# A change to a kernel

A Trainium2 kernel in raw Bass. Each change is traced through the code before it is run; then its result is given, and at the end why.

## The inputs

The reference program's inputs, by name, type and shape:

~~~text
x: float32 [8, 512, 256]
ctx_1024: float32 [8, 64, 256]
mask_Bx1x1xS2_ff0: float32 [8, 1, 1, 64]
L0_xattn_wq: float32 [256, 256]
L0_xattn_bq: float32 [256]
L0_xattn_wk: float32 [256, 256]
L0_xattn_bk: float32 [256]
L0_xattn_wv: float32 [256, 256]
L0_xattn_bv: float32 [256]
L0_xattn_wo: float32 [256, 256]
L0_xattn_bo: float32 [256]
L0_ffn_w_router: float32 [256]
L0_ffn_w_block: float32 [256, 256]
L1_xattn_Wq: float32 [256, 256]
L1_xattn_bq: float32 [256]
L1_xattn_Wk: float32 [256, 256]
L1_xattn_bk: float32 [256]
L1_xattn_Wv: float32 [256, 256]
L1_xattn_bv: float32 [256]
L1_xattn_Wo: float32 [256, 256]
L1_xattn_bo: float32 [256]
L1_ffn_gate_w: float32 [8, 256]
L1_ffn_gate_up_proj: float32 [8, 2048, 256]
L1_ffn_down_proj: float32 [8, 256, 1024]
~~~

## The kernel

This version passes the check below. Parts that the changes do not touch are left out, as marked.

~~~python
from contextlib import ExitStack
import numpy as np
import concourse.bass as bass
from concourse import mybir
P = 128
B, S, D = 8, 512, 256
SK = 64
H, DH = 16, 16
T = B * S
# ... lines 10 to 15 stand in the diff
NG = NPAIR // GP
KEEP = int(S * 0.75)
E, F = 8, 1024
FC = F // P
TOPK = 2
TT = 256
MINT = 2
PAD = TT
CAP = T + MINT * TT
NTMAX = T * TOPK // TT + MINT * E
ROW = D + E + 1
NEG = -1.0e9
EPS = 1e-5
SCALE = float(DH) ** -0.5
# ... lines 30 to 36 stand in the diff
def build(nc, x_in, ctxT_in, maskr_in, maskc_in, w_in, bcol_in, bv_in, bo_in, wb_in, wr_in, gate_in, gu_in, dn_in,
          const_in, sel_in, tok_in, pad_in, zero_in, out):
    f32, f32r, bf16, i32 = mybir.dt.float32, mybir.dt.float32r, mybir.dt.bfloat16, mybir.dt.int32
    ALU, ACT, AX = mybir.AluOpType, mybir.ActivationFunctionType, mybir.AxisListType
    slots = nc.dram_tensor("slots", [E * CAP, ROW], f32).ap()
    ctx = ExitStack()
    ds = bass.ds
    NB2 = 2 * B
# ... lines 45 to 48 left out
    def asf(ap):
        return ap.bitcast(f32)
    with ctx:
        bank = [ctx.enter_context(nc.psum_tensor(f"bank{i}", [P, 512], f32)) for i in range(8)]
        ident = sb("ident", [P, P], f32)
        bounds = sb("bounds", [1, E + 1 + E], i32)
        w_lay, k_lay = [None, None], [None, None]
        with ExitStack() as early:
            w_lay[0] = [sb(f"w0{p}", [P, 4, KD, D], f32r, early) for p in "hl"]
            k_lay[0] = [sb(f"k0{p}", [P, KD, B * SK], f32r, early) for p in "hl"]
        graw = sb("graw", [P, KD, 2 * F], f32)
        draw = sb("draw", [P, FC, D], f32)
        att = ExitStack()
        with att:
            a = lambda name, shape, dt, c=att: sb(name, shape, dt, c)
            x = a("x", [P, T // P, D], f32)
            const = a("const", [P, C_N], f32)
            tokid = a("tokid", [P, T // P], i32)
            sel = a("sel", [P, (NPAIR + 1) * P], f32r)
            mrow = sel[:, NPAIR * P:]
            trib = a("trib", [P, P], bf16)
            oneb = a("oneb", [P, P], bf16)
            epst = a("epst", [P, 1], f32)
            w_lay[1] = [a(f"w1{p}", [P, 4, KD, D], f32r) for p in "hl"]
# ... lines 73 to 79 stand in the diff
            mkc = a("mkc", [P, B], f32)
            mkb = [a(f"mkb{p}", [P, 1], f32) for p in range(2)]
            xn = a("xn", [P, TJ, D], f32)
            x2 = [a(f"x2{p}", [P, TJ, ROW], f32) for p in range(2)]
# ... lines 84 to 90 stand in the diff
            wrh = a("wrh", [P, KD, P], f32r)
            wrl = a("wrl", [P, KD, P], f32r)
            gt = a("gt", [P, KD, E], f32)
            keep = a("keep", [P, 2, TJ], f32)
            sc = a("sc", [P, TJ, 1], f32)
            lg = a("lg", [P, TJ, E], f32)
            m1 = a("m1", [P, TJ], f32)
            rank = a("rank", [P, TJ, E], f32)
            pick = a("pick", [P, TJ, E], f32)
            pickb = a("pickb", [P, TJ, E], bf16)
            es = a("es", [P, TJ, E], f32)
            ex = a("ex", [P, TJ, E], f32)
# ... lines 103 to 109 stand in the diff
            ci = a("ci", [P, 2, E + 1], i32)
            with ExitStack() as raw:
                craw = a("craw", [P, KD * B * 2 * SK], f32, raw)
                wraw = [a(f"wraw{l}", [P, 4, KD, D], f32, raw) for l in range(2)]
                selraw = a("selraw", [P, (NPAIR + 1) * P], f32, raw)
                mraw = a("mraw", [P, B * SK], f32, raw)
# ... lines 116 to 118 left out
            pr = a("pr", [P, NPAIR, S], f32)
            rec = a("rec", [P, 2, TJ, 2 * GP], f32)
            cf = a("cf", [P, TJ, D], f32)
            ch = a("ch", [P, KD, S], f32r)
            cl = a("cl", [P, KD, S], f32r)
            with ExitStack() as routing:
# ... lines 125 to 130 stand in the diff
            cmp2 = a("cmp2", [P, TJ, P], bf16)
            with ExitStack() as cx:
                chi = a("chi", [P, KD * B * 2 * SK], f32r, cx)
# ... lines 134 to 146 stand in the diff
            scattered = [g.scattered0, g.scattered1]
            block = att.enter_context(nc.Block())
            def pipeline(eng, step):
                def loop(n0, layer, side):
                    with eng.Fori(0, 2) as i:
                        for par in range(2):
                            step(i * 2 + (n0 + par), par, layer, layer, layer, side, side)
                step(0, 0, 0, 0, 0, None, None)
                step(1, 1, 0, 0, 0, "ffn", None)
                loop(2, 0, "ffn")
                step(6, 0, 0, 0, 1, "ffn", "ffn")
                step(7, 1, 0, 1, 1, "ffn", "ffn")
                step(8, 0, 1, 1, 1, "ffn", "ffn")
                step(9, 1, 1, 1, 1, "moe", "ffn")
                loop(10, 1, "moe")
                step(14, 0, 1, 1, None, "moe", "moe")
                step(15, 1, 1, None, None, "moe", "moe")
            def tiles(n, layer, j=0, w=TJ):
# ... lines 165 to 170 stand in the diff
                eng.wait_ge(g.bounds_ok, 1)
                with eng.Fori(0, E // 2) as e:
                    r = eng.value_load(bounds[0:1, ds(e * 2 + (E + 1 + half), 1)], min_val=0, max_val=E * CAP - PAD)
                    eng.dma_start(slots[ds(r, PAD), :], pad_in[0:PAD, :]).then_inc(g.pads, 16)
            @block.sync
            def _(sp):
                sp.dma_start(wraw[0][:], w_in[0]).then_inc(g.w0_in, 16)
                sp.dma_start(bcol[:], bcol_in).then_inc(g.w0_in, 16)
                for b in range(2):
                    sp.dma_start(x[:, b * TJ:(b + 1) * TJ, :],
                                 x_in[b * S:(b + 1) * S, :].rearrange("(t p) d -> p t d", p=P)).then_inc(g.x0_in, 16)
                sp.dma_start(wraw[1][:], w_in[1]).then_inc(g.w2_in, 16)
                sp.dma_start(wbraw[:], wb_in).then_inc(g.w1_in, 16)
                sp.dma_start(wrraw[:], wr_in).then_inc(g.w1_in, 16)
                sp.dma_start(bo[:], bo_in).then_inc(g.w1_in, 16)
                sp.dma_start(gt[:], gate_in).then_inc(g.w1_in, 16)
                sp.dma_start(tokid[:], tok_in).then_inc(g.w1_in, 16)
                for b in range(2, B):
                    sp.dma_start(x[:, b * TJ:(b + 1) * TJ, :],
                                 x_in[b * S:(b + 1) * S, :].rearrange("(t p) d -> p t d", p=P)).then_inc(g.x_in, 16)
# ... lines 191 to 204 stand in the diff
            def _(pool):
                pool.memset(mm[:].bitcast(i32), 0)
                pool.memset(mkr[:].bitcast(i32), 0)
                pool.memset(mx[:], 0.0)
                pool.memset(oneb[:], 1.0)
                pool.memset(epst[:], EPS).then_inc(g.pool_ready, 1)
                def keys(n, par, layer):
                    if isinstance(n, int) and n == 0:
                        pool.wait_ge(g.k_lo, 2 * KD)
                        pool.wait_ge(g.v_done, 2 * B)
# ... lines 215 to 228 stand in the diff
                                       v_lay[layer][:, ds(n - layer * B, 1), :, :].rearrange("p o a d -> p (o a) d").unsqueeze(2).to_broadcast([P, NPAIR, 2, DH]),
                                       const[:, C_HALF:C_HALF + 2].unsqueeze(1).unsqueeze(3).to_broadcast([P, NPAIR, 2, DH]),
                                       ALU.mult).then_inc(g.kblk, 1)
                def update(m, par):
                    xb, n2 = x[:, tiles(m, 0), :], x2[par][:, :, 0:D]
                    pool.wait_ge(g.keep_ok, m + 1)
                    pool.wait_ge(g.gelu, m * 2 + 2)
                    pool.tensor_tensor(n2, n2, keep[:, 1, :].unsqueeze(2).to_broadcast([P, TJ, D]), ALU.mult).then_inc(g.x_skip1, 1)
                    pool.tensor_tensor(gl[:], gl[:], keep[:, 0, :].unsqueeze(2).to_broadcast([P, TJ, D]), ALU.mult).then_inc(g.x_skip1, 1)
                    pool.wait_ge(g.x_skip1, m * 2 + 1)
                    pool.sem_inc(g.passed_p, 1)
                    pool.tensor_tensor(xb, xb, n2, ALU.add).then_inc(g.x_skip, 1)
                    pool.wait_ge(g.x_skip, m + 1)
                    pool.sem_inc(g.passed_p, 1)
                    pool.tensor_tensor(xb, xb, gl[:], ALU.add).then_inc(g.ffn_x, 1)
                def add_bo(n, layer):
                    pool.wait_ge(g.xn_ready, n + 1)
                    xb = x[:, tiles(n, layer), :]
                    pool.sem_inc(g.passed_p, 1)
                    pool.tensor_tensor(xb, xb, bo[:, layer, :].unsqueeze(1).to_broadcast([P, TJ, D]), ALU.add).then_inc(g.x_bo, 1)
                def scatter(m, par):
                    pool.wait_ge(g.slot_ok, m - (B - 1))
                    pool.wait_ge(g.xrow_ok, m - (B - 1))
                    pool.sem_inc(g.passed_p, 1)
                    for kk in range(TOPK):
# ... lines 254 to 256 left out
                    pool.wait_ge(scattered[par], (m - (B + par)) * (TOPK * TJ * 8) + TOPK * TJ * 16)
                    pool.sem_inc(g.rows_left, 1)
# ... lines 259 to 264 left out
                def step(n, par, cur, nxt, nn, side, prev):
                    if nxt is not None:
                        keys(n + 1, 1 - par, nxt)
                    if prev == "ffn":
                        update(n - 2, par)
                    if prev == "moe":
                        pool.wait_ge(g.padded, E * 16)
                        scatter(n - 2, par)
                    if nn is not None:
                        add_bo(n + 2, nn)
# ... lines 275 to 278 left out
            def _(act):
                act.preload_act_table_set("natural_log_exp_and_others")
                act.dma_start(craw[:], ctxT_in).then_inc(g.w0_in, 16)
                act.dma_start(const[:], const_in).then_inc(g.const_in, 16)
# ... lines 283 to 287 left out
                def rstd(c, t):
                    act.wait_ge(g.stats, c + 1)
                    act.activation(rs[:, 0, t], mv[:, t, 1], ACT.Ln, bias=epst[:, 0:1]).then_inc(g.ln_act, 1)
                    act.wait_ge(g.ln_act, c + 1)
                    act.activation(rs[:, 1, t], rs[:, 0, t], ACT.Exp, scale=-0.5).then_inc(g.rstd_act, 1)
                def normed(n, c, layer, t0=0):
                    act.wait_ge(g.rstd, c + 1)
                    act.sem_inc(g.passed_a, 1)
                    for j in range(TJ):
                        ins = act.activation(xn[:, j, :], xt(n, layer, j), ACT.Identity, bias=rs[:, 4, t0 + j:t0 + j + 1],
                                             scale=rs[:, 3, t0 + j:t0 + j + 1])
                    ins.then_inc(g.xn_ready, 1)
                def normed2(m, par, side, c, first):
                    act.wait_ge(g.rstd, c + 1)
                    if side == "moe":
# ... lines 303 to 306 left out
                    act.sem_inc(g.passed_a, 1)
                    for j in range(TJ):
                        t = slice(TJ + j, TJ + j + 1)
                        ins = act.activation(x2[par][:, j, 0:D], xt(m, layer_of(side), j), ACT.Identity, bias=rs[:, 4, t], scale=rs[:, 3, t])
# ... lines 311 to 315 left out
                def x2T_hi(m, side):
                    if side == "moe":
                        act.wait_ge(g.ffn_x, B)
                    for c in range(KD):
                        act.wait_ge(g.x2T_ps, m * KD + (c + 1))
                        act.activation(xh[:, c, :] if side == "ffn" else x2T[:, c, :], bank[4 + c][:], ACT.Copy).then_inc(g.x2T_hi, 1)
# ... lines 322 to 328 stand in the diff
                def exps(n, par, layer, pairs):
                    for p in pairs:
                        act.wait_ge(g.st_ps, n * NPAIR + (p + 1))
                        act.activation(pr[:, p, :], bank[4 + p % 2][:], ACT.Exp, scale=SCALE,
                                       bias=mkb[par][:, 0:1] if layer else 0.0).then_inc(g.exp_done, 1)
                def ctx_hi(n):
                    for c in range(KD):
                        act.wait_ge(g.cT_ps, n * KD + (c + 1))
                        act.activation(ch[:, c, :], bank[6 + c][:], ACT.Copy).then_inc(g.ctx_hi, 1)
                def gelu(m, first):
                    if not first:
                        act.wait_ge(g.ffn_x, m)
                    for i, u in enumerate((1, 0)):
# ... lines 342 to 357 left out
                rstd(0, slice(0, 2 * TJ))
                normed(0, 0, 0)
                for layer in range(2):
# ... lines 361 to 366 left out
                    for c in range(KD):
                        act.wait_ge(g.kv_ps, layer * (KD + B) + c + 1)
                        act.activation(k_lay[layer][0][:, c, :], bank[c][:], ACT.Identity,
                                       bias=bcol[:, layer, 1, c:c + 1]).then_inc(g.k_hi, 1)
# ... lines 371 to 374 left out
                act.sem_inc(g.exp_done, 2)
                act.wait_ge(g.mask_ready, 1)
                def step(n, par, cur, nxt, nn, side, prev):
                    exps(n, par, cur, (0, 1))
                    if nxt is not None:
                        xT(n + 1)
                    exps(n, par, cur, (2, 3))
                    rstd(n + 1, slice(0 if nn is not None else TJ, 2 * TJ if side else TJ))
                    if nxt is not None:
                        q_hi(n + 1, 1 - par, nxt)
                    if prev == "moe":
                        ex_(n - 2)
                    exps(n, par, cur, (4, 5))
                    exps(n, par, cur, (6, 7))
                    if side:
                        normed2(n - 1, 1 - par, side, n + 1, prev != side or isinstance(n, int) and n == 2)
                    if nn is not None:
                        normed(n + 2, n + 1, nn)
                    if side:
                        x2T_hi(n - 1, side)
                    ctx_hi(n)
                    if nxt is not None:
                        m_hi(n + 1)
                    if side == "ffn":
                        srow_copy(n - 1)
                        gelu(n - 1, prev is None)
                pipeline(act, step)
                rstd(NB2 + 1, slice(TJ, 2 * TJ))
                ex_(NB2 - 2)
                normed2(NB2 - 1, 1, "moe", NB2 + 1, False)
                x2T_hi(NB2 - 1, "moe")
                ex_(NB2 - 1)
# ... lines 407 to 418 stand in the diff
                def wts(layer, i, cols=slice(None)):
                    return [[w_lay[layer][p][:, i, k, cols] for k in range(KD)] for p in range(2)]
                def transposes(src, b0, done):
                    for c in range(KD):
                        for j in range(TJ):
                            ins = pe.transpose(bank[b0 + c][:, j * P:(j + 1) * P], src[:, j, c * P:(c + 1) * P], ident[:])
# ... lines 425 to 431 left out
                def q_proj(n, layer):
                    pe.wait_ge(g.xT_lo, n * KD + KD)
                    for c in range(KD):
                        wh, wl = wts(layer, 0, slice(c * P, (c + 1) * P))
                        three(bank[c][:], wh, wl, chunks(xh), chunks(xl)).then_inc(g.q_ps, 1)
                def maxima(n, par, layer, units):
# ... lines 438 to 461 stand in the diff
                        pe.matmul(bank[4 + p % 2][:], sel[:, p * P:(p + 1) * P], mm[:], start=False, stop=True).then_inc(g.st_ps, 1)
                def values(n, par, i):
                    pe.wait_ge(g.exp_done, n * NPAIR + (GP * (i + 1) + 2))
                    if i >= 2:
                        pe.wait_ge(g.ctx_f, n * NG + (i - 1))
                    W = 2 * (DH + 1)
# ... lines 468 to 472 left out
                    ins.then_inc(g.pv_ps, 1)
                def ctx_T(n):
                    pe.wait_ge(g.ctx_f, n * NG + NG)
                    transposes(cf, 6, g.cT_ps)
                def out_proj(n, layer):
                    pe.wait_ge(g.ctx_lo, n * KD + KD)
                    wh, wl = wts(layer, 3)
                    for u in range(2):
                        for t in range(2):
                            j = slice((2 * u + t) * P, (2 * u + t + 1) * P)
                            ins = three(bank[u][:, t * D:(t + 1) * D], chunks(ch, j), chunks(cl, j), wh, wl)
                        ins.then_inc(g.o_ps, 1)
                def ffn_mm(m):
                    for u in (1, 0):
                        if u == 0:
                            pe.wait_ge(g.srow, m + 1)
                        for t in range(2):
                            j = slice((2 * u + t) * P, (2 * u + t + 1) * P)
                            ins = three(bank[2 + u][:, t * D:(t + 1) * D], chunks(xh, j), chunks(xl, j), chunks(wbh), chunks(wbl))
                        ins.then_inc(g.f_ps, 1)
                def router(m):
                    pe.wait_ge(g.x2T_lo, m * KD + KD)
                    three(bank[2][:], chunks(wrh), chunks(wrl), chunks(xh), chunks(xl)).then_inc(g.srow_ps, 1)
# ... lines 496 to 524 left out
                for layer in range(2):
# ... lines 526 to 528 left out
                    cview = lambda t: [t[:, k * B * 2 * SK:(k + 1) * B * 2 * SK].rearrange("p (b r s) -> p b r s", r=2, s=SK)[:, :, 0, :] for k in range(KD)]
                    for c in range(KD):
                        wh, wl = wts(layer, 1, slice(c * P, (c + 1) * P))
                        three(bank[c][:], wh, wl, cview(chi), cview(clo)).then_inc(g.kv_ps, 1)
                    wh, wl = wts(layer, 2)
                    for b in range(B):
                        if layer or b >= 4:
                            pe.wait_ge(g.v_done, layer * B + b - 3)
                        dup = lambda t: [t[:, (k * B + b) * 2 * SK:(k * B + b + 1) * 2 * SK] for k in range(KD)]
                        three(bank[4 + b % 4][:, 0:D], dup(chi), dup(clo), wh, wl).then_inc(g.kv_ps, 1)
# ... lines 539 to 546 stand in the diff
                def step(n, par, cur, nxt, nn, side, prev):
                    pe.wait_ge(g.q_lo, n * KD + KD)
                    scores(n, par, (0, 1))
                    pe.wait_ge(g.x_new, n * 2 + 1)
                    if nxt is not None:
                        tr(n + 1)
                    scores(n, par, (2, 3))
                    if prev == "ffn":
                        pe.wait_ge(g.score, n - 1)
                    values(n, par, 0)
                    if nxt is not None:
                        q_proj(n + 1, nxt)
                    scores(n, par, (4, 5))
                    values(n, par, 1)
                    if prev == "ffn":
                        count(n - 2)
                    if prev == "moe":
# ... lines 564 to 571 stand in the diff
                            pe.wait_ge(g.slot_read, n - B - 1)
                        maxima(n + 1, 1 - par, nxt, (0, 1))
                    values(n, par, 2)
                    if nxt is not None:
                        maxima(n + 1, 1 - par, nxt, (2, 3))
                    values(n, par, 3)
                    if nxt is not None:
                        maxima(n + 1, 1 - par, nxt, (4, 5))
                    if side:
                        tr2(n - 1, 1 - par)
                    if nxt is not None:
                        maxima(n + 1, 1 - par, nxt, (6, 7))
                    if side == "moe" and nxt is None:
                        gates(n - 1)
                    ctx_T(n)
                    if nxt is not None:
                        maxima_T(n + 1)
                        pe.wait_ge(g.q_lo, (n + 1) * KD + KD)
                    out_proj(n, cur)
                    if side and nxt is not None:
                        pe.wait_ge(g.m_lo, n + 2)
                    if side == "ffn":
# ... lines 594 to 596 left out
                    if side == "moe" and nxt is not None:
                        gates(n - 1)
                pipeline(pe, step)
                positions(NB2 - 2)
                tr2(NB2 - 1, 1)
# ... lines 602 to 605 left out
            def _(v):
                tri8 = const[:, C_TRI8:C_TRI8 + E * E].rearrange("p (e f) -> p e f", f=E)
                NROUTE = 13
                def stats(c, groups):
# ... lines 610 to 614 left out
                    v.sem_inc(g.passed_v, 1)
# ... lines 616 to 619 left out
                def newton(c, t):
                    v.wait_ge(g.rstd_act, c + 1)
                    v.tensor_tensor(rs[:, 2, t], rs[:, 1, t], rs[:, 1, t], ALU.mult).then_inc(g.newton, 1)
                    v.wait_ge(g.newton, c * 4 + 1)
                    v.scalar_tensor_tensor(rs[:, 2, t], mv[:, t, 1], EPS, rs[:, 2, t], ALU.add, ALU.mult).then_inc(g.newton, 1)
                    v.wait_ge(g.newton, c * 4 + 2)
                    v.tensor_scalar(rs[:, 2, t], rs[:, 2, t], -0.5, 1.5, ALU.mult, ALU.add).then_inc(g.newton, 1)
                    v.wait_ge(g.newton, c * 4 + 3)
                    v.tensor_tensor(rs[:, 3, t], rs[:, 1, t], rs[:, 2, t], ALU.mult).then_inc(g.newton, 1)
                    v.wait_ge(g.newton, c * 4 + 4)
                    v.scalar_tensor_tensor(rs[:, 4, t], mv[:, t, 0], -1.0, rs[:, 3, t], ALU.mult, ALU.mult).then_inc(g.rstd, 1)
                def lo(b0, hi, low, src, i, done):
                    for c in range(KD):
                        v.wait_ge(src, i * KD + (c + 1))
                        v.tensor_tensor(low[:, c, :], bank[b0 + c][:], asf(hi[:, c, :]), ALU.subtract).then_inc(done, 1)
# ... lines 635 to 642 stand in the diff
                        v.wait_ge(g.s_ps, n * TJ * KD + (u + 1))
                        v.tensor_reduce(mx[:, j, c * HH:(c + 1) * HH], bank[2 + c][:].rearrange("p (h k) -> p h k", k=SK),
# ... lines 645 to 651 stand in the diff
                                           ALU.mult, ALU.subtract).then_inc(g.m_lo, 1)
                def ctx_f(n, i):
                    v.wait_ge(g.pv_ps, n * NG + (i + 1))
                    o = bank[6 + i % 2][:, 0:TJ * GP * 2 * (DH + 1)].rearrange("p (t h c) -> p t h c", h=2 * GP, c=DH + 1)
                    v.reciprocal(rec[:, i % 2, :, :], o[:, :, :, DH]).then_inc(g.rec_done, 1)
                    v.wait_ge(g.rec_done, n * NG + (i + 1))
                    w = 2 * GP * DH
                    v.tensor_tensor(cf[:, :, i * w:(i + 1) * w].rearrange("p t (h c) -> p t h c", c=DH), o[:, :, :, 0:DH],
                                    rec[:, i % 2, :, :].unsqueeze(3).to_broadcast([P, TJ, 2 * GP, DH]), ALU.mult).then_inc(g.ctx_f, 1)
                def x_up(n, layer):
                    v.wait_ge(g.x_bo, n + 1)
                    for u in range(2):
                        v.wait_ge(g.o_ps, n * 2 + (u + 1))
                        xb = x[:, tiles(n, layer, 2 * u, 2), :]
                        v.tensor_tensor(xb, bank[u][:].rearrange("p (t d) -> p t d", t=2), xb, ALU.add).then_inc(g.x_new, 1)
# ... lines 667 to 669 left out
                def compare(m):
                    v.wait_ge(g.score, m + 1)
                    for j in range(TJ):
                        w = (j + 1) * P
                        v.tensor_scalar(cmp1[:, j, 0:w], srow[:, 0:w], sc[:, j, :], None, ALU.is_lt)
                        if j < TJ - 1:
                            v.tensor_scalar(cmp1[:, j, w:S], srow[:, w:S], sc[:, j, :], None, ALU.is_le)
                        ins = v.scalar_tensor_tensor(cmp2[:, j, :], srow[:, w - P:w], sc[:, j, :],
                                                     const[:, C_TRI:C_TRI + P], ALU.is_equal, ALU.mult)
# ... lines 679 to 686 left out
                def gating(m, par):
# ... lines 688 to 690 left out
                    v.tensor_tensor(es[:], lg[:], m1[:].unsqueeze(2).to_broadcast([P, TJ, E]), ALU.subtract).then_inc(g.lg_sb, 1)
# ... lines 692 to 698 left out
                    v.tensor_scalar(pickb[:], rank[:], float(TOPK), None, ALU.is_lt).then_inc(g.sel_b, 1)
                    dep(v.tensor_scalar(pick[:], rank[:], float(TOPK), None, ALU.is_lt), m, 7)
                def weights(m, par):
# ... lines 702 to 706 left out
                    v.tensor_copy(x2[par][:, :, D + E].bitcast(i32), tokid[:, tiles(m, 1)]).then_inc(g.xrow_ok, 1)
                def slots_of(m, par):
# ... lines 709 to 711 left out
                    v.tensor_tensor(run[:], run[:], bank[3][:, TJ * E:(TJ + 1) * E], ALU.add).then_inc(g.slot_read, 1)
# ... lines 713 to 717 left out
                v.sem_inc(g.x_new, 1)
                v.sem_inc(g.max_done, 2)
                v.sem_inc(g.rows_left, 2)
# ... lines 721 to 723 left out
                v.tensor_tensor(w_lay[0][1][:], wraw[0][:], asf(w_lay[0][0][:]), ALU.subtract).then_inc(g.w_lo, 1)
# ... lines 725 to 731 left out
                v.tensor_copy(run[:], const[:, C_BASE:C_BASE + E]).then_inc(g.v_ready, 1)
                v.wait_ge(g.w_hi, 2)
                v.tensor_tensor(w_lay[1][1][:], wraw[1][:], asf(w_lay[1][0][:]), ALU.subtract).then_inc(g.w_lo, 1)
                for layer in range(2):
                    for c in range(KD):
                        v.wait_ge(g.k_hi, layer * KD + c + 1)
                        v.scalar_tensor_tensor(k_lay[layer][1][:, c, :], bank[c][:], bcol[:, layer, 1, c:c + 1],
                                               asf(k_lay[layer][0][:, c, :]), ALU.add, ALU.subtract).then_inc(g.k_lo, 1)
# ... lines 740 to 752 left out
                v.tensor_scalar(mkc[:], mkc[:], NEG, None, ALU.mult).then_inc(g.setup, 1)
                v.wait_ge(g.setup, 1)
                for r in (0, 32):
                    last = v.tensor_copy(mkr[r:r + 1, :], mraw[r:r + 1, :])
                last.then_inc(g.setup, 1)
                v.wait_ge(g.setup, 2)
                v.tensor_tensor(mkr[32:33, :], mraw[32:33, :], asf(mkr[32:33, :]), ALU.subtract).then_inc(g.mask_ready, 1)
# ... lines 760 to 763 left out
                def step(n, par, cur, nxt, nn, side, prev):
                    if side:
                        v.wait_ge(g.x_new, n * 2 + 1)
                    stats(n + 1, ([(n + 2, nn, 0)] if nn is not None else []) + ([(n - 1, layer_of(side), TJ)] if side else []))
                    if prev == "ffn":
                        score(n - 2)
                    if nxt is not None:
                        lo(0, xh, xl, g.xT_hi, n + 1, g.xT_lo)
                    newton(n + 1, slice(0 if nn is not None else TJ, 2 * TJ if side else TJ))
                    ctx_f(n, 0)
                    if prev == "ffn":
                        compare(n - 2)
                    if prev == "moe":
                        gating(n - 2, par)
                    if nxt is not None:
                        q_lo(n + 1, 1 - par, nxt)
                    ctx_f(n, 1)
                    if prev == "ffn":
                        keeps(n - 2)
                    if prev == "moe":
                        slots_of(n - 2, par)
                        weights(n - 2, par)
                    if nxt is not None:
                        maxes(n + 1, (0, 1))
                    ctx_f(n, 2)
                    if nxt is not None:
                        maxes(n + 1, (2, 3))
                    ctx_f(n, 3)
                    if nxt is not None:
                        maxes(n + 1, (4, 5, 6, 7))
                        maxes_twice(n + 1)
                    if side == "moe" and nxt is None:
                        gating(n - 1, 1 - par)
                    lo(6, ch, cl, g.ctx_hi, n, g.ctx_lo)
                    if nxt is not None:
                        m_lo(n + 1)
                    if side == "ffn":
                        lo(4, xh, xl, g.x2T_hi, n - 1, g.x2T_lo)
                    x_up(n, cur)
                pipeline(v, step)
                v.wait_ge(g.x_new, NB2 * 2 + 1)
# ... lines 805 to 830 left out
        moe(nc, sb, sem, bank, ident, bounds, graw, draw, g.graw_in, scattered, g.pads, slots, gu_in, dn_in, out)
def moe(nc, sb, sem, bank, ident, bounds, graw, draw, graw_in, scattered, pads, slots, gu_in, dn_in, out):
    f32, f32r, i32 = mybir.dt.float32, mybir.dt.float32r, mybir.dt.int32
    ALU, ACT = mybir.AluOpType, mybir.ActivationFunctionType
    ds = bass.ds
# ... lines 836 to 838 left out
    with ExitStack() as m:
# ... lines 840 to 858 left out
        def experts(eng, tile):
            def expert(e, par, more):
                lo = eng.value_load(bounds[0:1, ds(e, 1)], min_val=0, max_val=NTMAX - MINT)
                hi = eng.value_load(bounds[0:1, ds(e + 1, 1)], min_val=MINT, max_val=NTMAX)
# ... lines 863 to 871 left out
        def _(sp):
            for s in scattered:
                sp.wait_ge(s, B // 2 * TOPK * TJ * 16)
            sp.wait_ge(pads, E * 16)
            def tile(t, e, lo, par, more):
                sp.wait_ge(g.x_read, t + 1)
                row = nc.s_assert_within(e * CAP + (t - lo) * TT, 0, E * CAP - TT,
                                         skip_runtime_bounds_check_because="an expert has at most CAP / TT tiles")
                sp.dma_start(xs[:], slots[ds(row, TT), :].rearrange("(s p) r -> p s r", p=P)).then_inc(g.x_in, 16)
            experts(sp, tile)
            last = sp.value_load(bounds[0:1, E:E + 1], min_val=MINT, max_val=NTMAX)
            sp.wait_ge(g.x_read, last + 1)
            sp.dma_start(xs[:], slots[0:TT, :].rearrange("(s p) r -> p s r", p=P)).then_inc(g.x_in, 16)
        @block.gpsimd
        def _(pool):
            pool.sem_inc(g.y_free, 1)
            last = pool.value_load(bounds[0:1, E:E + 1], min_val=MINT, max_val=NTMAX)
            with pool.Fori(0, last) as t:
                pool.wait_ge(g.y_ok, t + 2)
                pool.sem_inc(g.passed, 1)
                for s in range(SJ):
                    pool.indirect_dma_start(out, bass.IndirectOffsetOnAxis(ap=tk[:, s, :], axis=0),
                                            y[:, s, :], None, compute_op=ALU.add).then_inc(g.added, 16)
                pool.wait_ge(g.added, t * (SJ * 16) + SJ * 16)
                pool.sem_inc(g.y_free, 1)
        @block.scalar
        def _(act):
            def piece(c, par):
                act.activation(inner(gw[par][0], c), inner(graw, c), ACT.Copy)
                act.activation(dw[par][0][:, c, :], draw[:, c, :], ACT.Copy).then_inc(g.w_hi, 1)
            def load(e):
                act.dma_start(graw[:], gu_in[ds(e, 1)].rearrange("o p k f -> p (o k) f")).then_inc(g.w_in, 16)
                act.dma_start(draw[:], dn_in[ds(e, 1)].rearrange("o p k f -> p (o k) f")).then_inc(g.w_in, 16)
# ... lines 905 to 930 left out
            act.wait_ge(graw_in, 32)
# ... lines 932 to 934 left out
            act.dma_start(graw[:], gu_in[1]).then_inc(g.w_in, 16)
            act.dma_start(draw[:], dn_in[1]).then_inc(g.w_in, 16)
# ... lines 937 to 977 left out
        def _(v):
            v.sem_inc(g.x_read, 1)
            v.sem_inc(g.y_ok, 1)
            v.sem_inc(g.h_f, NB)
            def piece(n, c, par):
                v.wait_ge(g.w_hi, n + (c + 1))
                v.tensor_tensor(inner(gw[par][1], c), inner(graw, c), inner(gw[par][0], c).bitcast(f32), ALU.subtract)
                v.tensor_tensor(dw[par][1][:, c, :], draw[:, c, :], dw[par][0][:, c, :].bitcast(f32), ALU.subtract).then_inc(g.w_lo, 1)
            def xT(t):
                v.wait_ge(g.xT_hi, t + 1)
                v.tensor_tensor(xl[:], bank[0][:], xh[:].bitcast(f32), ALU.subtract).then_inc(g.xT_lo, 1)
                v.tensor_copy(meta[0][:], xs[:, :, D:ROW]).then_inc(g.x_read, 1)
            def h_f(t, f):
                v.wait_ge(g.silu, t * FC + (f + 1))
                v.tensor_tensor(hf[f % 4][:], bank[2 + f % NB][:, TT:2 * TT], sg[f % 2][:], ALU.mult).then_inc(g.h_f, 1)
            def h_lo(t, f):
                v.wait_ge(g.h_hi, t * FC + (f + 1))
                v.tensor_tensor(hl[:, f, :], hf[f % 4][:], hh[:, f, :].bitcast(f32), ALU.subtract).then_inc(g.h_lo, 1)
            def tile(t, e, lo, par, more):
# ... lines 997 to 1012 left out
                v.tensor_copy(wt[:], meta[1][:, :, ds(e, 1)]).then_inc(g.wt_ok, 1)
                v.wait_ge(g.wt_ok, t + 1)
                v.wait_ge(g.y_ps, t + 1)
                for s in range(SJ):
                    ins = v.tensor_scalar(y[:, s, :], bank[6][:, s * D:(s + 1) * D], wt[:, s, :], None, ALU.mult)
                ins.then_inc(g.y_ok, 1)
            for c in range(FC):
                piece(0, c, 0)
            xT(0)
            experts(v, tile)
def _constants():
    c = np.zeros((P, C_N), np.float32)
# ... lines 1025 to 1031 stand in the diff
        if r % 32 < H:
            n, h = (r % 32) // 2, (r % 32) % 2
            sel[r, n, h * SK:(h + 1) * SK] = 1
    sel[0, NPAIR] = sel[32, NPAIR] = 1
    e = np.arange(E + 1)
    c[:, C_TRI8:C_TRI8 + (E + 1) * E] = (np.arange(E)[None, :] < e[:, None]).reshape(1, -1)
    c[:, C_BASE:C_BASE + E] = np.arange(E) * CAP
    tok = (np.arange(T // P)[None, :] * P + p[:, None]).astype(np.int32)
    pad = np.zeros((MINT * TT, ROW), np.float32)
    pad[:, ROW - 1] = (T + np.arange(MINT * TT)).astype(np.int32).view(np.float32)
    return c, sel.reshape(P, -1), tok, pad, np.zeros((MINT * TT, D), np.float32)
def kernel(**inputs):
    import concourse.bacc as bacc
    from concourse.bass_utils import run_bass_kernel_spmd
    i = {k: np.asarray(v) for k, v in inputs.items()}
    def rows(w):
        return np.ascontiguousarray(w.reshape(-1, P, w.shape[-1]).transpose(1, 0, 2))
    w = [[rows(i[f"L0_xattn_w{n}"].T) for n in "qkvo"], [rows(i[f"L1_xattn_W{n}"]) for n in "qkvo"]]
    bias = lambda n: np.stack([i[f"L{l}_xattn_b{n}"] for l in range(2)])
    bcol = np.stack([bias("q"), bias("k")], 1).reshape(2, 2, KD, P).transpose(3, 0, 1, 2)
    every = lambda v: np.broadcast_to(v[None], (P,) + v.shape)
    ctxT = rows(i["ctx_1024"].reshape(B * SK, D).T).reshape(P, KD, B, 1, SK).repeat(2, axis=3).reshape(P, -1)
    mask = i["mask_Bx1x1xS2_ff0"].reshape(B, SK)
    router = rows(np.broadcast_to(i["L0_ffn_w_router"][:, None], (D, P)))
    gu = i["L1_ffn_gate_up_proj"].transpose(0, 2, 1).reshape(E, KD, P, 2 * F).transpose(0, 2, 1, 3)
    dn = i["L1_ffn_down_proj"].transpose(0, 2, 1).reshape(E, FC, P, D).transpose(0, 2, 1, 3)
    const, sel, tok, pad, zero = _constants()
    arrays = dict(
        x_in=i["x"].reshape(T, D), ctxT_in=ctxT, maskr_in=mask.reshape(1, B * SK), maskc_in=np.concatenate([mask.T, mask.T]),
        w_in=np.stack([np.stack(l, 1) for l in w]), bcol_in=bcol, bv_in=every(bias("v")), bo_in=every(bias("o")),
        wb_in=rows(i["L0_ffn_w_block"]), wr_in=router, gate_in=rows(i["L1_ffn_gate_w"].T),
        gu_in=gu, dn_in=dn, const_in=const, sel_in=sel, tok_in=tok, pad_in=pad, zero_in=zero)
# ... lines 1064 to 1070 left out
~~~

## The check

Each version is built for the chip and then run in the instruction-level simulator with its race detector on. The run must end, and the outputs must be finite and agree with the reference within bounds. A version can fail by a data race, a semaphore race, a deadlock, NaN or inf, wrong values, a read of memory that it has not written, or a refusal by the build. The simulator fills memory that was never written with NaN and refuses most reads of bytes that still belong to an earlier tile. The race detector takes semaphore waits and drains, with what follows from them, as order. Queue order serves between TensorE's matmuls and transposes, except in the row-tile case below; on another engine it does not order a compute instruction's write after an earlier compute instruction's read, whatever the distance. It also counts as data races, when nothing orders them, two engines on one PSUM bank and 32-partition quadrant, reads included; two matmuls from different row tiles of one tiling mode into one bank and quadrant; and two Pool instructions in which different Q7 cores both read or both write the same 16 partitions, the cores being counted from each operand's start partition. A wait on an engine's compute instruction covers its earlier compute instructions. Most reads of SBUF or PSUM bytes last written under another tensor's name are refused, padding included.

## Change 1, to the kernel above

~~~diff
--- before.py
+++ after.py
@@ -10,6 +10,7 @@
 TJ = S // P
 KD = D // P
 HH = H // KD
+QH = HH // 2
 NPAIR = H // 2
 PH = NPAIR // 2
 GP = 2
@@ -30,7 +31,7 @@
 C_ID = 0
 C_TRI = C_ID + P
 C_BD = C_TRI + P
-C_HALF = C_BD + HH
+C_HALF = C_BD + QH
 C_TRI8 = C_HALF + 2
 C_BASE = C_TRI8 + (E + 1) * E
 C_N = C_BASE + E
@@ -73,7 +74,8 @@
             k_lay[1] = [a(f"k1{p}", [P, KD, B * SK], f32r) for p in "hl"]
             v_lay = [a(f"v{l}", [P, B, NPAIR, DH], f32) for l in range(2)]
             bcol = a("bcol", [P, 2, 2, KD], f32)
-            kb = [a(f"kb{p}", [P, 2, KD, HH * SK], f32r) for p in range(2)]
+            kt = a("kt", [P, 2, KD, QH * SK], f32r)
+            kb = [a(f"kb{p}", [P, 2, KD, 2, QH * SK], f32r) for p in range(2)]
             vb = [a(f"vb{p}", [P, NPAIR, 2, DH + 1], f32) for p in range(2)]
             mkr = a("mkr", [P, B * SK], f32r)
             bo = a("bo", [P, 2, D], f32)
@@ -84,7 +86,7 @@
             st = a("st", [P, 2 * TJ, 6], f32)
             mv = a("mv", [P, 2 * TJ, 2], f32)
             rs = a("rs", [P, 5, 2 * TJ], f32)
-            mx = a("mx", [P, TJ, P], f32)
+            mx = a("mx", [P, TJ + 1, P // 2], f32)
             mm = a("mm", [P, S], f32r)
             wbh = a("wbh", [P, KD, D], f32r)
             wbl = a("wbl", [P, KD, D], f32r)
@@ -103,7 +105,6 @@
             sm = a("sm", [P, 2, TJ], f32)
             run = a("run", [P, E], f32)
             slot = a("slot", [P, TJ, E], f32)
-            s2 = a("s2", [P, TOPK, TJ, E], f32)
             sf = a("sf", [P, TOPK, TJ], f32)
             si = [a(f"si{p}", [P, TOPK, TJ], i32) for p in range(2)]
             cn = a("cn", [P, 4, E + 1], f32)
@@ -125,6 +126,7 @@
                 x2T = a("x2T", [P, KD, S], f32, routing)
                 r1 = a("r1", [P, TJ, E, E], f32, routing)
                 r2 = a("r2", [P, TJ, E, E], f32, routing)
+                s2 = a("s2", [P, TOPK, TJ, E], f32, routing)
             gl = a("gl", [P, TJ, D], f32)
             srow = a("srow", [P, S], f32)
             cmp1 = a("cmp1", [P, TJ, S], bf16)
@@ -134,13 +136,12 @@
                 clo = a("clo", [P, KD * B * 2 * SK], f32r, cx)
             xh = a("xh", [P, KD, S], f32r)
             xl = a("xl", [P, KD, S], f32r)
-            qh = [a(f"qh{p}", [P, KD, S], f32r) for p in range(2)]
-            ql = [a(f"ql{p}", [P, KD, S], f32r) for p in range(2)]
+            qq = [a(f"qq{p}", [P, KD, 2, S], f32r) for p in range(2)]
             g = type("Sems", (), {k: sem(k) for k in (
                 "x0_in x_in const_in w0_in w1_in w2_in pool_ready setup v_ready mask_ready c_hi w_hi "
                 "w_lo kv_ps k_hi k_lo v_done bn stats ln_act rstd_act newton rstd xn_ready x2_ready "
                 "xT_ps xT_hi xT_lo x2T_ps x2T_hi x2T_lo q_ps q_hi q_lo s_ps max_done max_twice mT_ps m_hi m_lo "
-                "st_ps exp_done pv_ps rec_done ctx_f cT_ps ctx_hi ctx_lo o_ps x_bo x_new kblk passed_v passed_a "
+                "st_ps exp_done pv_ps rec_done ctx_f cT_ps ctx_hi ctx_lo o_ps x_bo x_new kb_in kblk passed_v passed_a "
                 "passed_p ones f_ps gelu srow_ps srow sc_ps score cmp cnt_ps keep_ok x_skip1 x_skip ffn_x lg_ps lg_sb exps "
                 "sel_b pos_ps slot_read slot_ok xrow_ok rows_left scattered0 scattered1 x_out bounds_ok route counts "
                 "wb_hi graw_in padded pads").split()})
@@ -165,6 +166,8 @@
                 return ds(n * TJ + (j - layer * B * TJ), w)
             def xt(n, layer, j):
                 return x[:, tiles(n, layer, j, 1), :].rearrange("p o d -> p (o d)")
+            LO, HI = slice(0, P // 2), slice(P // 2, P)
+            QUARTERS = ((LO, 0, LO, HI), (HI, 1, HI, LO))
             def layer_of(side):
                 return 0 if side == "ffn" else 1
             def pad_slots(eng, half):
@@ -191,14 +194,27 @@
                 sp.dma_start(out[T:T + MINT * TT, :], zero_in).then_inc(g.x_out, 16)
                 with sp.Fori(0, E) as e:
                     sp.dma_start(slots[ds(e * CAP + PAD, (MINT - 1) * TT), :], pad_in[PAD:MINT * TT, :]).then_inc(g.padded, 16)
-                sp.wait_ge(g.o_ps, 2 * B)
-                sp.wait_ge(g.kblk, B)
-                sp.dma_start(graw[:], gu_in[0]).then_inc(g.graw_in, 16)
-                sp.dma_start(draw[:], dn_in[0]).then_inc(g.graw_in, 16)
-                with sp.Fori(0, B) as b:
-                    sp.wait_ge(g.x_new, (b + B) * 2 + 3)
-                    sp.dma_start(out[ds(b * S, S), :].rearrange("(t p) d -> p t d", p=P),
-                                 x[:, ds(b * TJ, TJ), :]).then_inc(g.x_out, 16)
+                def keys_in(n, par):
+                    sp.wait_ge(g.kblk, n + 1)
+                    for q, src in enumerate((LO, HI)):
+                        for dst in (LO, HI):
+                            sp.dma_start(asf(kb[par][dst, :, :, q, :]), asf(kt[src, :, :, :])).then_inc(g.kb_in, 16)
+                def x_to_out(n):
+                    sp.wait_ge(g.x_new, n * 2 + 3)
+                    sp.dma_start(out[ds(n * S - B * S, S), :].rearrange("(t p) d -> p t d", p=P),
+                                 x[:, tiles(n, 1), :]).then_inc(g.x_out, 16)
+                keys_in(0, 0)
+                def step(n, par, cur, nxt, nn, side, prev):
+                    if nxt is not None:
+                        keys_in(n + 1, 1 - par)
+                    if side == "moe":
+                        x_to_out(n - 1)
+                    if side == "moe" and prev == "ffn":
+                        sp.wait_ge(g.o_ps, 2 * B)
+                        sp.dma_start(graw[:], gu_in[0]).then_inc(g.graw_in, 16)
+                        sp.dma_start(draw[:], dn_in[0]).then_inc(g.graw_in, 16)
+                pipeline(sp, step)
+                x_to_out(NB2 - 1)
                 pad_slots(sp, 0)
                 sp.wait_ge(g.x_out, (B + 1) * 16)
             @block.gpsimd
@@ -215,14 +231,16 @@
                         pool.wait_ge(g.const_in, 96)
                     else:
                         pool.wait_ge(g.mT_ps, n)
+                        pool.wait_ge(g.kb_in, n * 64)
+                        pool.sem_inc(g.passed_p, 1)
                     if isinstance(n, int) and n < 2:
                         pool.tensor_copy(vb[par][:, :, :, DH:DH + 1], const[:, C_HALF:C_HALF + 2].unsqueeze(1).unsqueeze(3).to_broadcast([P, NPAIR, 2, 1]))
                     for part in range(2):
                         for c in range(KD):
                             pool.tensor_tensor(
-                                kb[par][:, part, c, :].rearrange("p (h k) -> p h k", h=HH),
-                                asf(k_lay[layer][part][:, c, ds(n * SK - layer * B * SK, SK)]).unsqueeze(1).to_broadcast([P, HH, SK]),
-                                const[:, C_BD:C_BD + HH].unsqueeze(2).to_broadcast([P, HH, SK]), ALU.mult)
+                                kt[:, part, c, :].rearrange("p (h k) -> p h k", h=QH),
+                                asf(k_lay[layer][part][:, c, ds(n * SK - layer * B * SK, SK)]).unsqueeze(1).to_broadcast([P, QH, SK]),
+                                const[:, C_BD:C_BD + QH].unsqueeze(2).to_broadcast([P, QH, SK]), ALU.mult)
                     if layer:
                         pool.tensor_copy(mkb[par][:], mkc[:, ds(n - B, 1)])
                     pool.tensor_tensor(vb[par][:, :, :, 0:DH],
@@ -322,7 +340,9 @@
                 def q_hi(n, par, layer):
                     for c in range(KD):
                         act.wait_ge(g.q_ps, n * KD + (c + 1))
-                        act.activation(qh[par][:, c, :], bank[c][:], ACT.Identity, bias=bcol[:, layer, 0, c:c + 1]).then_inc(g.q_hi, 1)
+                        for rows, q, hi, lo in QUARTERS:
+                            ins = act.activation(qq[par][hi, c, q, :], bank[c][rows, :], ACT.Identity, bias=bcol[rows, layer, 0, c:c + 1])
+                        ins.then_inc(g.q_hi, 1)
                 def m_hi(n):
                     act.wait_ge(g.mT_ps, n + 1)
                     act.activation(mm[0:64, :], bank[2][0:64, :], ACT.Copy, scale=-1.0).then_inc(g.m_hi, 1)
@@ -407,12 +427,12 @@
                 pad_slots(act, 1)
             @block.tensor
             def _(pe):
-                def three(o, ahi, alo, bhi, blo, last=True):
+                def three(o, ahi, alo, bhi, blo):
                     n = len(ahi)
                     for c in range(n):
                         pe.matmul(o, ahi[c], bhi[c], start=c == 0, stop=False)
                         pe.matmul(o, ahi[c], blo[c], start=False, stop=False)
-                        ins = pe.matmul(o, alo[c], bhi[c], start=False, stop=last and c == n - 1)
+                        ins = pe.matmul(o, alo[c], bhi[c], start=False, stop=c == n - 1)
                     return ins
                 def chunks(t, *rest):
                     return [t[(slice(None), k) + rest] for k in range(KD)]
@@ -438,24 +458,24 @@
                     for u in units:
                         j, c = u // KD, u % KD
                         pe.wait_ge(g.max_done, n * TJ * KD + (u + 1))
-                        ins = pe.matmul(bank[2 + c][:], qh[par][:, c, j * P:(j + 1) * P], kb[par][:, 0, c, :],
-                                        start=True, stop=not layer)
                         if layer:
-                            ins = pe.matmul(bank[2 + c][:], mrow, mkr[:, ds(n * SK - B * SK, SK)].unsqueeze(1).to_broadcast([P, HH, SK]),
-                                            start=False, stop=True)
+                            pe.matmul(bank[2 + c][:], mrow, mkr[:, ds(n * SK - B * SK, SK)].unsqueeze(1).to_broadcast([P, HH, SK]),
+                                      start=True, stop=False)
+                        for q in range(2):
+                            ins = pe.matmul(bank[2 + c][:, q * QH * SK:(q + 1) * QH * SK], qq[par][:, c, q, j * P:(j + 1) * P],
+                                            kb[par][:, 0, c, q, :], start=not layer, stop=not layer or q == 1)
                         ins.then_inc(g.s_ps, 1)
                 def maxima_T(n):
                     pe.wait_ge(g.max_twice, n + 1)
                     for j in range(TJ):
-                        ins = pe.transpose(bank[2][:, j * P:(j + 1) * P], mx[:, j, :], ident[:])
+                        ins = pe.transpose(bank[2][:, j * P:(j + 1) * P], mx[:, j:j + 2, :].rearrange("p a b -> p (a b)"), ident[:])
                     ins.then_inc(g.mT_ps, 1)
                 def scores(n, par, pairs):
                     for p in pairs:
-                        c, o = p // PH, (p % PH) * P
+                        c, q, o = p // PH, p % PH // 2, p % 2 * P
                         pe.wait_ge(g.exp_done, n * NPAIR + (p + 1))
-                        k_ = kb[par]
-                        three(bank[4 + p % 2][:], [k_[:, 0, c, o:o + P]], [k_[:, 1, c, o:o + P]],
-                              [qh[par][:, c, :]], [ql[par][:, c, :]], last=False)
+                        for part in range(2):
+                            pe.matmul(bank[4 + p % 2][:], kb[par][:, part, c, q, o:o + P], qq[par][:, c, q, :], start=part == 0, stop=False)
                     if pairs[0] == 0:
                         pe.wait_ge(g.m_lo, n + 1)
                     for p in pairs:
@@ -539,8 +559,9 @@
                 pe.wait_ge(g.k_lo, 2 * KD)
                 tr(0)
                 q_proj(0, 0)
-                pe.wait_ge(g.q_hi, KD)
+                pe.wait_ge(g.q_lo, KD)
                 pe.wait_ge(g.kblk, 1)
+                pe.wait_ge(g.kb_in, 64)
                 maxima(0, 0, 0, range(TJ * KD))
                 maxima_T(0)
                 pe.wait_ge(g.v_done, 2 * B)
@@ -564,8 +585,9 @@
                         positions(n - 2)
                     scores(n, par, (6, 7))
                     if nxt is not None:
-                        pe.wait_ge(g.q_hi, (n + 1) * KD + KD)
+                        pe.wait_ge(g.q_lo, (n + 1) * KD + KD)
                         pe.wait_ge(g.kblk, n + 2)
+                        pe.wait_ge(g.kb_in, n * 64 + 128)
                         if prev == "ffn":
                             pe.wait_ge(g.keep_ok, n - 1)
                         if prev == "moe":
@@ -635,8 +657,10 @@
                 def q_lo(n, par, layer):
                     for c in range(KD):
                         v.wait_ge(g.q_hi, n * KD + (c + 1))
-                        v.scalar_tensor_tensor(ql[par][:, c, :], bank[c][:], bcol[:, layer, 0, c:c + 1], asf(qh[par][:, c, :]),
-                                               ALU.add, ALU.subtract).then_inc(g.q_lo, 1)
+                        for rows, q, hi, lo in QUARTERS:
+                            ins = v.scalar_tensor_tensor(qq[par][lo, c, q, :], bank[c][rows, :], bcol[rows, layer, 0, c:c + 1],
+                                                         asf(qq[par][hi, c, q, :]), ALU.add, ALU.subtract)
+                        ins.then_inc(g.q_lo, 1)
                 def maxes(n, units):
                     for u in units:
                         j, c = u // KD, u % KD
@@ -645,7 +669,7 @@
                                         AX.X, ALU.max).then_inc(g.max_done, 1)
                 def maxes_twice(n):
                     v.wait_ge(g.max_done, n * TJ * KD + (TJ * KD + 2))
-                    v.tensor_copy(mx[:, :, 32:32 + H], mx[:, :, 0:H]).then_inc(g.max_twice, 1)
+                    v.tensor_copy(mx[:, 0:TJ, 32:32 + H], mx[:, 0:TJ, 0:H]).then_inc(g.max_twice, 1)
                 def m_lo(n):
                     v.wait_ge(g.m_hi, n + 1)
                     v.scalar_tensor_tensor(mm[32:64, :], bank[2][32:64, :], -1.0, asf(mm[32:64, :]),
@@ -1025,7 +1049,7 @@
     p = np.arange(P)
     c[:, C_ID:C_ID + P] = np.eye(P)
     c[:, C_TRI:C_TRI + P] = p[:, None] < p[None, :]
-    c[:, C_BD:C_BD + HH] = (p[:, None] // DH) == np.arange(HH)[None, :]
+    c[:, C_BD:C_BD + QH] = (p[:, None] // DH) % QH == np.arange(QH)[None, :]
     c[:, C_HALF:C_HALF + 2] = (p[:, None] // SK) == np.arange(2)[None, :]
     sel = np.zeros((P, NPAIR + 1, P), np.float32)
     for r in range(2 * 32):
~~~

### Trace

1. Hunks in order.
- `QH = HH // 2` is 4. `C_BD` shrinks from 8 to 4 columns.
- New `kt` [P,2,KD,256]; `kb[p]` becomes [P,2,KD,2,256].
- `mx` becomes [P,5,64]. `s2` moves into `routing`. `qh`/`ql` become `qq[p]` [P,KD,2,S]. New semaphore `kb_in`; new `QUARTERS`.
- SP gains a pipeline: `keys_in`, `x_to_out`, and the `graw`/`draw` loads moved to one step.
- Pool `keys` writes `kt` and waits on `kb_in`.
- `q_hi`/`q_lo` work in 64-row halves.
- PE `three` loses `last`; `maxima`, `maxima_T`, `scores` use the new layouts and wait on `q_lo` and `kb_in`.
- `maxes_twice` is sliced; the constants follow.

2. Space, in bytes per partition. `kt` adds 4096, `mx` goes from 2048 to 1280, `s2` gives back 256, `const` 16; `kb` and `qq` keep their totals. Net is +3056. The `att` tensors are all printed, so a total can be formed.
- `ident` 512, `bounds` 68, `graw`+`draw` 24576: 25156.
- `x` 32768, `const` 1368, `tokid` 128, `sel` 4608, `trib`/`oneb`/`epst` 516: 64544.
- `w1` 16384, `k1` 8192, `v` 8192, `bcol` 32, `kt` 4096, `kb` 16384, `vb` 2176, `mkr`/`bo` 4096, `mkc`/`mkb` 40: 124136.
- `xn` 4096, `x2` 8480, `st`/`mv`/`rs` 416, `mx` 1280, `mm` 2048, `wbh`/`wbl` 4096, `wrh`/`wrl` 2048: 146600.
- `gt` through `ci`: 1336, giving 147936.
- `pr` 16384, `rec` 128, `cf`/`ch`/`cl` 12288, `gl` 4096, `srow` 2048, `cmp1` 4096, `cmp2` 1024, `xh`/`xl` 8192, `qq` 16384: 64640.

Sum 212576. Rounding each tensor to 32 bytes would add about 224: 212800. The Trainium skill's SBUF page gives about 208 KiB usable, 212992. It fits narrowly; the helper `sb` is left out, so its padding is unseen. The `raw` overlay is about half of 64640 in its printed part.

3. Does `s2` collide in its new place? `x2T` (4096), `r1`, `r2` (1024 each) end at 6144 in the overlay, exactly where `cmp1` starts (`gl` 4096 + `srow` 2048). So `s2` lies on the first 256 bytes of `cmp1`. The last use of `cmp1` is `compare(7)` and PE `count(7)`, both in step 9. `slots_of(8)` comes in step 10, after `keeps(7)`. The wait inside `keeps` is left out, but PE itself waits `keep_ok` before `maxima(10)`, whose `s_ps` V's `maxes(10)` awaits in step 9. That orders `s2` after PE's reads.

4. `qq0` now covers the bytes of `clo` (offset 8192 of `cx`). PE reads `clo` in the k/v projections, before `q_proj(0, 0)` on its queue. ACT's `act.wait_ge(g.q_ps, ...)` covers those reads, and V waits `q_hi`. No unordered write remains.

5. Are the values right? `QUARTERS` for q=0: rows 0–63, hi to 0–63, lo to 64–127. For q=1: rows 64–127, hi to 64–127, lo to 0–63. `keys_in` copies `kt[src]`, src = half q, into both halves of `kb[..., q, :]`. The contraction over 128 rows is then (hi + lo) · k for the four heads of that half. The mask `(p // DH) % QH` puts head h of each half at column 64h. In `scores`, p=5 gives c=1, q=0, o=128: heads 10 and 11. For p=7, q=1, o=128: heads 14 and 15. Two matmuls over `part` give k hi plus k lo, so the product is complete.

6. Legality of the halves. V reads PSUM rows 0–63 and `qq` rows 0–63 and writes 64–127; q=1 is the reverse. There is one SBUF tensor input, and `bcol[rows]` starts in its quadrant, since `hi` equals `rows`. The Trainium skill's Vector page makes an instruction hang-prone only with two SBUF tensor inputs in different quadrants, so this is none. One PSUM input is allowed. ACT keeps one partition range throughout. The four DMAs bitcast both sides to f32, so no cast is asked of the SP queue, and partitions stay in dim 0.

7. Could the bank's written bits spoil `maxima`? Layer 0: q=0 and q=1 both start in one bank. The second clears bits but not data, and nothing accumulates after. Layer 1: the mask matmul starts over all 512 columns, then both halves add with `start=False` onto set bits. Only columns 256–511 get `stop=True`, and the skill's PSUM page says last_mm has no observable effect on hardware.

8. `maxima_T` reads `mx[:, j:j+2, :]`, 128 contiguous columns. Output rows 0–63 are tile j; rows 64–127 are j+1, or the memset zeros at j=3. Only `bank[2][0:64]` and `[32:64]` are used. `pool.memset(mx[:], 0.0)` fills the extra row.

9. `kt` and `kb` ordering. Each tile gives 4×16 = 64.
- Tile 0: Pool writes `kt`, `kblk`=1, SP copies; PE waits `kb_in` 64.
- Tile 1: Pool waits `mT_ps` 1 and `kb_in` 64, so `kt` is free. PE in step 0 waits 128.
- Tile 8: Pool waits 512; PE in step 7 waits 7·64+128 = 576.
- Tile 15: Pool waits 960; PE waits 1024.

Can later copies fill an earlier count? The copies for tile n+1 need `kblk` n+2, and Pool first waits `kb_in` (n+1)·64. PE's wait for tile n precedes `maxima_T(n)`, whose `mT_ps` gates `keys(n+1)`. Each wait is therefore the full total issued.

Does a copy overwrite `kb[par]` under a reader? Tile n replaces tile n-2. `mT_ps` n comes from `maxima_T(n-1)` in PE step n-2, after all `scores(n-2)`. It reaches SP through Pool and `kblk`.

10. The SP block lost `sp.wait_ge(g.kblk, B)` before `graw` and `draw`, which lie on `w0`/`k0` (24576 bytes for each pair). The load runs only for side "moe", prev "ffn": step 9. There `keys_in(10, ...)` has already waited `kblk` 11, and `o_ps` 16 covers `out_proj(7)`. Pool's last `k0` read, in `keys(7)`, is covered by `kblk` 8.

11. `x_to_out`: steps 9 to 15 send tiles 8 to 14, then tile 15. With n=8: `x_new` ≥ 19, rows from 0, `tiles(8,1)` = 0. `x_new` is 2n+3 after step n. Eight transfers plus the zero one give 144 = (B+1)·16.

12. Deadlock through the new `q_lo` wait? In step n PE waits after `scores(6,7)`. V reaches `q_lo(n+1)` after `ctx_f(n,0)` and `compare` or `gating(n-2)`. ACT `ex_` needs `gating` and follows `q_hi(n+1)`, fed by PE `q_proj` earlier in the step. `slots_of`, needing `positions`, comes after `q_lo`. No cycle. SP's `keys_in(n+1)` precedes `x_to_out(n-1)`, which itself waits only for the end of step n-1, so PE's copy wait never depends on its own step's end.
V's prologue, where `q_lo(0)` must precede `maxes(0)`, stands in left-out lines.

13. Reuse of `qq`: `q_hi(n+2)` waits `q_ps` from PE step n+1, after `scores(n)` and PE's earlier `q_lo` wait. Both ACT's and V's overwrites are covered.

14. No fault is found. The riskiest new access is the SP copy into `kb[par]` while PE reads the other buffer, closed by `pool.wait_ge(g.mT_ps, n)` leading into `sp.wait_ge(g.kblk, n + 1)`, with `pool.wait_ge(g.kb_in, n * 64)` guarding `kt`. The remaining doubts are the few hundred bytes of space and the unseen prologue. The forecast is a pass.

Verdict before the run: it passes the check (chance of passing: 80 in 100).

### Result

The version passed the check.

## Why change 1 passed

A near version failed with a data race:

~~~text
RaceCondition: Single-core race (core 0)
READ(qq0) without proper synchronization with prior op WRITE(qq0) which is DVE instruction #66, but this READ is only synchronized with DVE instructions through #65.
Prior Instruction I-5238 : DVE TensorScalarPtr wait:S[q_hi]>=1 out=[dt.float32r@qq0_set+131072:[[2048, 64], [1, 512]]] in=[dt.float32@bank0_set:[[512, 64], [1, 512]], dt.float32@bcol_set:[[8, 64], [1, 1]], dt.float32@qq0_set:[[2048, 64], [1, 512]]] op0=AluOpType.add reverse0=False op1=AluOpType.subtract reverse1=False apply_transpose=False is_tensor_scalar_addr=False is_scalar_tensor_tensor=True is_tensor_tensor_scan=False negate_second_output=False 
[cut]
~~~

From that version to this one:

~~~diff
--- before.py
+++ after.py
@@ -560,5 +560,5 @@
                 tr(0)
                 q_proj(0, 0)
-                pe.wait_ge(g.q_hi, KD)
+                pe.wait_ge(g.q_lo, KD)
                 pe.wait_ge(g.kblk, 1)
                 pe.wait_ge(g.kb_in, 64)
@@ -586,5 +586,5 @@
                     scores(n, par, (6, 7))
                     if nxt is not None:
-                        pe.wait_ge(g.q_hi, (n + 1) * KD + KD)
+                        pe.wait_ge(g.q_lo, (n + 1) * KD + KD)
                         pe.wait_ge(g.kblk, n + 2)
                         pe.wait_ge(g.kb_in, n * 64 + 128)
~~~

The new access that could most easily break is the read of `qq` in `maxima`. Before the change it read only `qh`, so `pe.wait_ge(g.q_hi, KD)` covered it; the low part was in `ql`, read by `scores` after its own `q_lo` wait. Now `qq[par][:, c, q, ...]` spans 128 partitions: ACT writes one 64-row half in `q_hi`, Vector the other in `q_lo`. `q_hi` says nothing of the second write.

In hunk 1, `pe.wait_ge(g.q_lo, KD)` waits for 2, one increment per `c`, each on the later of two quarter writes. By the check's rule, that wait covers earlier Vector instructions too.

The near version waited on `q_hi` there. Its message names a DVE write at `qq0_set+131072`: 64 rows of 2048, so partition 64, `c`=0, `q`=0, after `S[q_hi]>=1`. That is the low half in `q_lo(0)`. The reader is cut off: likely the first matmul of `maxima(0)`, synchronized only through #65. Hunk 2 gives later tiles the same wait: `(n + 1) * KD + KD`. That gap alone was not run.

The deciding rule is the message's: the read must be ordered after this write. The skill's independent engines make the hazard real.

On a chip. No chip run of this version is shown, and a pass in the simulator leaves that open.

The trace in hindsight. The case rests on steps 5 and 12: step 5 shows that V's low half shares the contraction with ACT's high half, and step 12 traces the new `q_lo` wait, but only for deadlock. Step 13 treats only overwrites. None says that `maxima` must wait for V's write, which is the near version's fault, and step 14 ranks the `kb` copy first instead.

The counts hold on recount: 212576 bytes, `kb_in` 128, 576 and 1024, and 144 for `x_out`. Step 2 rested on the left-out `sb`, step 3 partly on `keeps`, and step 12 on the left-out prologue. The pass settles the space and that prologue for the build and simulator.

To carry over. When two tensors written by different engines are packed into one operand, check that each reader of the packed operand waits for the last writer of every part, including readers that formerly used only one tensor.
